# A change to a kernel

A Trainium2 kernel in raw Bass. Each change is traced through the code before it is run; then its result is given, and at the end why.

## The inputs

From the reference program:

~~~python
kernel_name = 'mk_xattn_ffn_d1_seqx_r4_0d354f'
~~~

The reference program's inputs, by name, type and shape:

~~~text
x: float32 [4, 512, 256]
ctx_1024: float32 [4, 512, 256]
mask_Bx1x1xS2_ff0: float32 [4, 1, 1, 512]
L0_xattn_W_Q: float32 [16, 256, 64]
L0_xattn_W_K: float32 [16, 256, 64]
L0_xattn_W_V: float32 [16, 256, 64]
L0_xattn_W_O: float32 [16, 64, 256]
L0_xattn_b_Q: float32 [16, 64]
L0_xattn_b_K: float32 [16, 64]
L0_xattn_b_V: float32 [16, 64]
L0_xattn_b_O: float32 [256]
L0_ffn_shared_w1: float32 [512, 256]
L0_ffn_shared_w2: float32 [256, 512]
L0_ffn_expert_w1: float32 [8, 512, 256]
L0_ffn_expert_w2: float32 [8, 256, 512]
L0_ffn_router_w: float32 [8, 256]
L0_ffn_ln_gamma: float32 [256]
L0_ffn_ln_beta: float32 [256]
~~~

## The kernel

This version passes the check below. Parts that the changes do not touch are left out, as marked.

~~~python
from contextlib import ExitStack
import concourse.bass as bass
from concourse import mybir
F32 = mybir.dt.float32
F32R = mybir.dt.float32r
ALU = mybir.AluOpType
ACT = mybir.ActivationFunctionType
AX = mybir.AxisListType
P = 128
B, S, D = 4, 512, 256
T = B * S
NT = T // P
KT = D // P
H, DH = 16, 64
HP = H // 2
QT = S // P
# ... lines 17 to 21 left out
SCALE = float(DH) ** -0.5
W8 = 1.0 / SCALE
FAR = -1e30
S_OFF = [P * i * (i + 1) // 2 for i in range(QT)]
S_W = [P * (i + 1) for i in range(QT)]
S_ALL = P * QT * (QT + 1) // 2
T_UNITS = [[0], [1, 3], [2]]
T_W = [S - P * j for j in range(QT)]
T_OFF = {0: 0, 1: T_W[0], 3: T_W[0] + T_W[1], 2: T_W[0] + T_W[1] + T_W[3]}
# ... lines 31 to 37 stand in the diff
            return ctx.enter_context(nc.sbuf_tensor(name, shape, dt))
        def sem(name):
            return ctx.enter_context(nc.semaphore(name))
        xh, xl = sb("xh", [P, KT, T], F32R), sb("xl", [P, KT, T], F32R)
        ch, cl = sb("ch", [P, KT, T], F32R), sb("cl", [P, KT, T], F32R)
        xin = sb("xin", [P, 2, QT, D])
        cin = sb("cin", [P, 2, KT, S])
        ident = sb("ident", [P, P])
        maskb = sb("maskb", [P, S])
        seen = sb("seen", [P, P])
        ignore = sb("ignore", [P, P])
        madd = sb("madd", [P, B, S_ALL])
        stats = sb("stats", [P, QT, 6])
        mv = sb("mv", [P, QT, 2])
        var_eps = sb("var_eps", [P, QT])
        neg_half = sb("neg_half", [P, QT])
# ... lines 54 to 60 stand in the diff
        NSB = 4
        sc = sb("sc", [P, NSB, S_ALL])
        mx = sb("mx", [P, NSB, QT])
        nm = sb("nm", [P, NSB, QT])
        rs = sb("rs", [P, NSB, QT])
        rc = sb("rc", [P, NSB, QT])
        ph, pl = sb("ph", [P, 2, S_ALL], F32R), sb("pl", [P, 2, S_ALL], F32R)
        zz = sb("zz", [P, 2, S])
        sps = ctx.enter_context(nc.psum_tensor("sps", [P, 3, 512], F32))
        tps = ctx.enter_context(nc.psum_tensor("tps", [P, 2, 512], F32))
        zps = ctx.enter_context(nc.psum_tensor("zps", [P, 512], F32))
        pps = ctx.enter_context(nc.psum_tensor("pps", [P, 2, 512], F32))
        SB_ = [(0, 0), (0, P), (1, 0), (2, 0)]
# ... lines 74 to 103 stand in the diff
                    sp.wait_ge(s_xt, b - 1)
# ... lines 105 to 129 stand in the diff
            pool.wait_ge(s_gp, 3)
            pool.affine_select(out=seen[:], in_=seen[:], compare_op=ALU.is_ge, fill=0.0, base=0,
                               pattern=[[-1, P]], channel_multiplier=1).then_inc(s_gp, 1)
            pool.affine_select(out=ignore[:], in_=ignore[:], compare_op=ALU.is_ge, fill=W8 * IGNORE, base=0,
                               pattern=[[-1, P]], channel_multiplier=1).then_inc(s_gp, 1)
            for b in range(B):
                k = b % 2
                pool.wait_ge(s_ve, b + 1)
                pool.tensor_tensor(rstd[:], var_eps[:], neg_half[:], ALU.pow).then_inc(s_rstd, 1)
# ... lines 139 to 146 stand in the diff
                pool.wait_ge(s_gp, 5 + 8 * b + 4)
                for i in range(QT):
                    dg = madd[:, b, S_OFF[i] + P * i:S_OFF[i] + P * (i + 1)]
# ... lines 150 to 172 stand in the diff
                    pe.wait_ge(s_xl, b)
                for kt in range(KT):
                    for t in range(QT):
                        last = pe.transpose(pps[:, kt, t * P:(t + 1) * P], xin[:, b % 2, t, kt * P:(kt + 1) * P], ident[:])
                last.then_inc(s_xt, 1)
# ... lines 178 to 262 stand in the diff
                cols = slice(b * S, (b + 1) * S)
                act.wait_ge(s_cin[b % 2], 16 * (b // 2 + 1))
# ... lines 265 to 323 stand in the diff
                for k in range(2):
                    dve.memset(buf[DH:P, k, 0, :].bitcast(F32), 0.0).then_inc(s_zero, 1)
                    dve.memset(buf[0:DH, k, 1, :].bitcast(F32), 0.0).then_inc(s_zero, 1)
            for b in range(B):
# ... lines 328 to 334 left out
                dve.tensor_scalar(var_eps[:], mv[:, :, 1], EPS, None, ALU.add).then_inc(s_ve, 1)
                dve.wait_ge(s_rstd, b + 1)
                for t in range(QT):
                    dve.tensor_scalar(xin[:, b % 2, t, :], xin[:, b % 2, t, :], mv[:, t, 0:1], rstd[:, t:t + 1],
                                      ALU.subtract, ALU.mult).then_inc(s_xn, 1)
                dve.wait_ge(s_xh, b + 1)
# ... lines 341 to 420 stand in the diff
        ht = ctx.enter_context(nc.sbuf_tensor("ht", [P, KT, T], F32))
        gate = ctx.enter_context(nc.sbuf_tensor("gate", [P, B, QT, NE + 1], F32))
        router(nc, ap, zt, x2, ht, gate)
        expert_loop(nc, ap, x2, ht, gate, out)
def router(nc, ap, zt, x2, ht, gate):
    ctx = ExitStack()
    with ctx:
        def sb(name, shape, dt=F32):
            return ctx.enter_context(nc.sbuf_tensor(name, shape, dt))
        def sem(name):
            return ctx.enter_context(nc.semaphore(name))
        ident = sb("ident2", [P, P])
# ... lines 433 to 438 stand in the diff
        hs = sb("hs", [P, KT, S])
        stats = sb("stats2", [P, QT, 6])
        mv = sb("mv2", [P, QT, 2])
# ... lines 442 to 447 left out
        ops = ctx.enter_context(nc.psum_tensor("ops", [P, 2, 512], F32))
        hps = ctx.enter_context(nc.psum_tensor("hps", [P, 2, 512], F32))
        rps = ctx.enter_context(nc.psum_tensor("rps", [P, QT, NE], F32))
        r_in, r_gp, r_x = sem("r_in"), sem("r_gp"), sem("r_x")
# ... lines 452 to 457 stand in the diff
             r_log: 1, r_e: 1, r_ez: 1, r_res: 4, r_h: 1}
        def at(turn, s, k):
            return turn * C[s] + (C[s] + k)
# ... lines 461 to 467 stand in the diff
                sp.dma_start(xg[:], ap["x"].rearrange("(b t p) d -> b p t d", b=B, p=P)[b]).then_inc(r_x, 16)
                zv = zt.rearrange("h p (b t q) -> b t p h q", b=B, q=P)
                for t in range(QT):
                    sp.wait_ge(r_o, at(b, r_o, max(t - 1, 0)))
                    sp.dma_start(zs[:, t % 2], zv[b, t]).then_inc(r_z[t % 2], 16)
        @block.gpsimd
        def _(pool):
            for s, c in C.items():
                pool.sem_inc(s, c)
# ... lines 477 to 479 left out
            for b in range(B):
                pool.memset(gate[:, b, :, 0:1], 1.0).then_inc(r_gp, 1)
            with pool.Fori(0, B) as b:
                for k in range(2):
                    pool.wait_ge(r_ve, at(b, r_ve, k + 1))
# ... lines 485 to 494 stand in the diff
                    last.then_inc(r_o, 1)
                pe.wait_ge(r_h, at(b, r_h, 1))
                pe.wait_ge(r_hc, at(b, r_hc, 0))
                for kt in range(KT):
                    for t in range(QT):
                        last = pe.transpose(hps[:, kt, t * P:(t + 1) * P], hg[:, t, kt * P:(kt + 1) * P], ident[:])
                last.then_inc(r_ht, 1)
                pe.wait_ge(r_hc, at(b, r_hc, 1))
                pe.wait_ge(r_ez, at(b, r_ez, 0))
                for t in range(QT):
                    for kt in range(KT):
                        last = pe.matmul(rps[:, t, :], hs[:, kt, t * P:(t + 1) * P], wr[:, kt, :], start=(kt == 0), stop=(kt == 1))
                last.then_inc(r_log, 1)
        @block.scalar
        def _(act):
            with act.Fori(0, B) as b:
                act.wait_ge(r_ht, at(b, r_ht, 1))
                act.wait_ge(r_log, at(b, r_log, 0))
                act.activation(hs[:], hps[:], ACT.Copy).then_inc(r_hc, 1)
                act.wait_ge(r_hc, at(b, r_hc, 1))
                act.activation(ht[:].rearrange("p k (b n) -> p k b n", b=B)[:, :, b, :], hs[:], ACT.Copy).then_inc(r_hd, 1)
                act.wait_ge(r_e, at(b, r_e, 1))
# ... lines 517 to 524 stand in the diff
                    count[0] += 1
                    ins.then_inc(r_dve, 1)
                    dve.wait_ge(r_dve, at(b, r_dve, count[0]))
                def row(k):
                    return rows[:, k:k + 1, :].to_broadcast([P, QT, D])
                def norm(src, dst, k):
                    for t in range(QT):
                        link(dve.bn_stats(stats[:, t, :], src[:, t, :]))
                    dve.sem_inc(r_passed, 1)
                    for t in range(QT):
                        link(dve.bn_aggr(mv[:, t, :], stats[:, t, :]))
                        dve.sem_inc(r_passed, 1)
                    dve.tensor_scalar(ve[:], mv[:, :, 1], EPS, None, ALU.add).then_inc(r_ve, 1)
                    dve.wait_ge(r_pow, at(b, r_pow, k + 1))
                    for t in range(QT):
                        link(dve.tensor_scalar(dst[:, t, :], src[:, t, :], mv[:, t, 0:1], rstd[:, t:t + 1],
                                               ALU.subtract, ALU.mult))
# ... lines 542 to 553 left out
                mx, em, es, ix, pr = (tiny[:, n] for n in range(5))
# ... lines 555 to 572 left out
def expert_loop(nc, ap, x2, ht, gate, out):
    ctx = ExitStack()
    with ctx:
        def sb(name, shape, dt=F32):
            return ctx.enter_context(nc.sbuf_tensor(name, shape, dt))
        def sem(name):
            return ctx.enter_context(nc.semaphore(name))
# ... lines 580 to 588 left out
        sps = ctx.enter_context(nc.psum_tensor("sps3", [P, 2, 512], F32))
        fps = ctx.enter_context(nc.psum_tensor("fps", [P, 4, 512], F32))
        yps = ctx.enter_context(nc.psum_tensor("yps", [P, 2, 512], F32))
# ... lines 592 to 594 left out
        C = {e_w: 32, e_dve: 9, e_abs: 2, e_sum: 1, e_t: 1, e_f: 16, e_g: 16, e_y: 16, e_ym: 16, e_acc: 16}
        def at(turn, s, k):
            return turn * C[s] + (C[s] + k)
# ... lines 598 to 613 left out
        def _(pe):
            pe.wait_ge(e_one, 1)
            with pe.Fori(0, NE + 1) as e:
# ... lines 617 to 627 left out
                for c in range(B):
                    for j in range(FT):
                        pe.wait_ge(e_g, at(e, e_g, max(4 * c + j - 3, 0)))
                        for kt in range(KT):
                            last = pe.matmul(fps[:, j, :], t1[:, kt, j * P:(j + 1) * P], ht[:, kt, c * S:(c + 1) * S],
# ... lines 633 to 635 left out
                    for t in range(QT):
                        n = 4 * c + t
                        pe.wait_ge(e_ym, at(e, e_ym, max(n - 1, 0)))
                        for j in range(FT):
                            last = pe.matmul(yps[:, n % 2, 0:D], g[:, c % 2, j, t * P:(t + 1) * P], t2[:, j, :],
# ... lines 641 to 651 left out
        def _(dve):
            with dve.Fori(0, NE + 1) as e:
# ... lines 654 to 673 left out
                link(dve.scalar_tensor_tensor(out=a2[:], in0=w2[:], scalar=-1.0, in1=hb2, op0=ALU.mult, op1=ALU.is_gt))
                dve.tensor_tensor(t2[:], t2[:], a2[:], ALU.subtract).then_inc(e_t, 1)
                for n in range(NT):
# ... lines 677 to 680 left out
                    dve.scalar_tensor_tensor(out=y[:, n % 2, :], in0=yps[:, n % 2, 0:D], scalar=gate[:, c, t, bass.ds(e, 1)],
                                             in1=s2b[:], op0=ALU.mult, op1=ALU.mult).then_inc(e_ym, 1)
                    dve.wait_ge(e_ym, at(e, e_ym, n + 1))
                    dve.tensor_tensor(x2[:, c, t, :], x2[:, c, t, :], y[:, n % 2, :], ALU.add).then_inc(e_acc, 1)
def kernel(**inputs):
    import numpy as _np
    import concourse.bacc as _bacc
    from concourse import mybir as _mybir
    from concourse.bass_utils import run_bass_kernel_spmd as _run
    a = {k: _np.asarray(v) for k, v in inputs.items()}
# ... lines 691 to 704 stand in the diff
        "w1": c(_np.concatenate([a[ffn + "shared_w1"][None], a[ffn + "expert_w1"]]).reshape(NE + 1, F, KT, P).transpose(0, 3, 2, 1)),
        "w2": c(_np.concatenate([a[ffn + "shared_w2"][None], a[ffn + "expert_w2"]]).reshape(NE + 1, D, FT, P).transpose(0, 3, 2, 1)),
        "wr": c(a[ffn + "router_w"].reshape(NE, KT, P).transpose(2, 1, 0)),
    }
    nc = _bacc.Bacc("TRN2", target_bir_lowering=False, num_devices=1)
# ... lines 710 to 716 stand in the diff
~~~

## The check

Each version is built for the chip and then run in the instruction-level simulator with its race detector on. The run must end, and the outputs must be finite and agree with the reference within bounds. A version can fail by a data race, a semaphore race, a deadlock, NaN or inf, wrong values, a read of memory that it has not written, or a refusal by the build. The simulator fills memory that was never written with NaN and refuses most reads of bytes that still belong to an earlier tile.

## Change 1, to the kernel above

~~~diff
--- before.py
+++ after.py
@@ -31,7 +31,7 @@
 def wait_alone(eng, s, value, passed):
     eng.wait_ge(s, value)
     eng.sem_inc(passed, 1)
-def attention(nc, x, ctx_t, mask, wkqv, bqkv, ident_d, zt):
+def attention(nc, x, ctx_t, mask, wkqv, bkq_d, ident_d, zt):
     ctx = ExitStack()
     with ctx:
         def sb(name, shape, dt=F32):
@@ -54,7 +54,8 @@
         rstd = sb("rstd", [P, QT])
         wraw = sb("wraw", [P, 3, KT, P])
         wh, wl = sb("wh", [P, 3, KT, P], F32R), sb("wl", [P, 3, KT, P], F32R)
-        bias = sb("bias", [P, 2, 4])
+        bias = sb("bias", [P, HP, 2])
+        bkq = sb("bkq", [P, 2])
         kh, kl = sb("kh", [P, 2, S], F32R), sb("kl", [P, 2, S], F32R)
         qh, ql = sb("qh", [P, 2, 2, S], F32R), sb("ql", [P, 2, 2, S], F32R)
         vv = sb("vv", [P, 2, QT, 2, 2 * DH], F32R)
@@ -74,30 +75,51 @@
         s_const = sem("s_const")
         s_xin = [sem(f"s_xin{k}") for k in range(2)]
         s_cin = [sem(f"s_cin{k}") for k in range(2)]
-        s_w, s_bias = sem("s_w"), [sem("s_bias0"), sem("s_bias1")]
-        s_zero = sem("s_zero")
-        s_gp = sem("s_gp")
+        s_zero, s_gp, s_tab, passed = sem("s_zero"), sem("s_gp"), sem("s_tab"), sem("passed")
         s_bn, s_agg, s_ve, s_rstd, s_xn = (sem(n) for n in ("s_bn", "s_agg", "s_ve", "s_rstd", "s_xn"))
         s_xt, s_xh, s_xl, s_chi, s_clo = (sem(n) for n in ("s_xt", "s_xh", "s_xl", "s_chi", "s_clo"))
-        s_tab = sem("s_tab")
-        s_wh, s_wl = sem("s_wh"), sem("s_wl")
+        s_wkq, s_wv, s_skq, s_sv = (sem(n) for n in ("s_wkq", "s_wv", "s_skq", "s_sv"))
         s_proj, s_hi, s_lo = sem("s_proj"), sem("s_hi"), sem("s_lo")
         s_sc, s_dg, s_max, s_nm, s_exp, s_rc, s_nrm = (sem(n) for n in ("s_sc", "s_dg", "s_max", "s_nm", "s_exp", "s_rc", "s_nrm"))
         s_t, s_ph, s_pl, s_z, s_zc, s_za = (sem(n) for n in ("s_t", "s_ph", "s_pl", "s_z", "s_zc", "s_za"))
         s_zo = [sem("s_zo0"), sem("s_zo1")]
-        passed = sem("passed")
         NH = 2 * B
-        C = {s_w: 16, s_bias[0]: 16, s_wh: 1, s_wl: 1,
-             s_proj: 3 * B, s_hi: 4 * B, s_lo: 4 * B, s_sc: 3 * NH, s_dg: 2 * NH, s_max: 4 * NH, s_nm: NH,
-             s_exp: 4 * NH, s_rc: NH, s_nrm: 4 * NH, s_t: 3 * NH, s_ph: 3 * NH, s_pl: 3 * NH,
-             s_z: NH, s_zc: NH, s_za: NH, s_zo[0]: 16 * B // 2, s_zo[1]: 16 * B // 2}
+        C = {s_wkq: 16, s_wv: 16, s_skq: 3, s_sv: 2, s_proj: 3 * B, s_hi: 4 * B, s_lo: 4 * B,
+             s_sc: 3 * NH, s_dg: 2 * NH, s_max: 4 * NH, s_nm: NH, s_exp: 4 * NH, s_rc: NH, s_nrm: 4 * NH,
+             s_t: 3 * NH, s_ph: 3 * NH, s_pl: 3 * NH, s_z: NH, s_zc: NH, s_za: NH,
+             s_zo[0]: 16 * B // 2, s_zo[1]: 16 * B // 2}
         def at(turn, s, k):
             return turn * C[s] + (C[s] + k)
-        steps = range(-4, NH)
+        K_, Q_, V_ = 0, 1, 2
+        def unit(which, u):
+            return 3 * (u - 1) if which == V_ else 3 * (u - 3) + 1 + which
+        def split(index):
+            return 4 * (index // 3) + (1, 2, 4)[index % 3] + (index < unit(V_, -1))
+        def projected(index):
+            return index + 1 + (index < unit(V_, -1))
+        START = dict(C)
+        START[s_proj] += unit(K_, 0) + 1
+        START[s_hi] += 4 * (unit(K_, 0) // 3) + 1 + 1
+        START[s_lo] = START[s_hi]
+        def step_projections(k, last):
+            which = (K_, Q_) if k % 2 else (V_,)
+            u = (k + 5) // 2 if k % 2 else (k + 2) // 2
+            return [(w, u) for w in which if 0 <= u < (B if last else B + 3)]
+        def schedule(eng, step):
+            for k in range(-5, 0):
+                step(0, k, False)
+            with eng.Fori(0, HP - 1) as hp:
+                for k in range(NH):
+                    step(hp, k, False)
+            for k in range(NH):
+                step(HP - 1, k, True)
+        def head(n, last):
+            return 0 <= n < (NH if last else NH + 3)
         block = ctx.enter_context(nc.Block())
         @block.sync
         def _(sp):
             sp.dma_start(ident[:], ident_d).then_inc(s_const, 16)
+            sp.dma_start(bias[:], bkq_d).then_inc(s_const, 16)
             for b in range(B):
                 k = b % 2
                 if b >= 2:
@@ -105,25 +127,32 @@
                     sp.wait_ge(s_clo, b - 1)
                 sp.dma_start(xin[:, k], x[b * S:(b + 1) * S, :].rearrange("(t p) d -> p t d", p=P)).then_inc(s_xin[k], 16)
                 sp.dma_start(cin[:, k], ctx_t[:, :, b * S:(b + 1) * S]).then_inc(s_cin[k], 16)
+                if b == 0:
+                    sp.dma_start(wraw[:, 0:2], wkqv[0, :, 0:2]).then_inc(s_wkq, 16)
+                    sp.dma_start(wraw[:, 2], wkqv[0, :, 2]).then_inc(s_wv, 16)
             for b in range(B):
                 if b:
                     sp.wait_ge(s_tab, b)
                 sp.dma_start(maskb[:], mask[b]).then_inc(s_const, 16)
-                sp.wait_ge(s_const, 16 * (b + 2))
-            with sp.Fori(0, HP) as hp:
-                sp.wait_ge(s_wl, at(hp, s_wl, 0))
-                sp.dma_start(wraw[:], wkqv[hp]).then_inc(s_w, 16)
-                sp.wait_ge(s_za, at(hp, s_za, 0))
-                sp.dma_start(bias[:, 0], bqkv[hp]).then_inc(s_bias[0], 16)
+                sp.wait_ge(s_const, 16 * (b + 3))
+            def turn(hp, last):
+                if not last:
+                    sp.wait_ge(s_skq, at(hp, s_skq, C[s_skq]))
+                    sp.dma_start(wraw[:, 0:2], wkqv[hp + 1, :, 0:2]).then_inc(s_wkq, 16)
+                    sp.wait_ge(s_sv, at(hp, s_sv, C[s_sv]))
+                    sp.dma_start(wraw[:, 2], wkqv[hp + 1, :, 2]).then_inc(s_wv, 16)
                 for u in range(B):
                     sp.wait_ge(s_za, at(hp, s_za, 2 * u + 2))
                     sp.dma_start(zt[hp, :, u * S:(u + 1) * S], zz[:, u % 2]).then_inc(s_zo[u % 2], 16)
+            with sp.Fori(0, HP - 1) as hp:
+                turn(hp, False)
+            turn(HP - 1, True)
             for k in range(2):
                 sp.wait_ge(s_zo[k], C[s_zo[k]] * (HP + 1))
         @block.gpsimd
         def _(pool):
-            for s, c in C.items():
-                pool.sem_inc(s, c)
+            for s in C:
+                pool.sem_inc(s, START[s])
             pool.memset(seen[:], 1.0).then_inc(s_gp, 1)
             pool.memset(ignore[:], 0.0).then_inc(s_gp, 1)
             pool.memset(neg_half[:], -0.5).then_inc(s_gp, 1)
@@ -139,8 +168,26 @@
                 pool.wait_ge(s_chi, b + 1)
                 pool.tensor_tensor(cl[:, :, b * S:(b + 1) * S], cin[:, k], ch[:, :, b * S:(b + 1) * S].bitcast(F32),
                                    ALU.subtract).then_inc(s_clo, 1)
+            def split_kq(turn, version):
+                wait_alone(pool, s_wkq, at(turn, s_wkq, 16 * (version + 1)), passed)
+                if version:
+                    wait_alone(pool, s_lo, at(turn, s_lo, split(unit(Q_, B - 1))), passed)
+                pool.tensor_copy(bkq[:], bias[:, turn + version, 0:2]).then_inc(s_skq, 1)
+                pool.tensor_copy(wh[:, 0:2], wraw[:, 0:2]).then_inc(s_skq, 1)
+                pool.wait_ge(s_skq, at(turn, s_skq, C[s_skq] * version + 2))
+                pool.tensor_tensor(wl[:, 0:2], wraw[:, 0:2], wh[:, 0:2].bitcast(F32), ALU.subtract).then_inc(s_skq, 1)
+            def split_v(turn, version):
+                wait_alone(pool, s_wv, at(turn, s_wv, 16 * (version + 1)), passed)
+                if version:
+                    wait_alone(pool, s_proj, at(turn, s_proj, projected(unit(V_, B - 1))), passed)
+                pool.tensor_copy(wh[:, 2], wraw[:, 2]).then_inc(s_sv, 1)
+                pool.wait_ge(s_sv, at(turn, s_sv, C[s_sv] * version + 1))
+                pool.tensor_tensor(wl[:, 2], wraw[:, 2], wh[:, 2].bitcast(F32), ALU.subtract).then_inc(s_sv, 1)
+            pool.wait_ge(s_const, 32)
+            split_kq(0, 0)
+            split_v(0, 0)
             for b in range(B):
-                pool.wait_ge(s_const, 16 * (b + 2))
+                pool.wait_ge(s_const, 16 * (b + 3))
                 for i in range(QT):
                     pool.tensor_scalar(madd[:, b, S_OFF[i]:S_OFF[i] + S_W[i]], maskb[:, 0:S_W[i]], W8, None,
                                        ALU.mult).then_inc(s_gp, 1)
@@ -150,23 +197,12 @@
                     pool.tensor_tensor(dg, dg, ignore[:], ALU.add).then_inc(s_gp, 1)
                 pool.wait_ge(s_gp, 5 + 8 * b + 8)
                 pool.sem_inc(s_tab, 1)
-            with pool.Fori(0, HP) as hp:
-                def nrm(n):
-                    wait_alone(pool, s_rc, at(hp, s_rc, n + 1), passed)
-                    for i in range(QT):
-                        e = sc[:, n % NSB, S_OFF[i]:S_OFF[i] + S_W[i]]
-                        pool.tensor_scalar(e, e, rc[:, n % NSB, i:i + 1], None, ALU.mult).then_inc(s_nrm, 1)
-                pool.wait_ge(s_w, at(hp, s_w, 16))
-                wait_alone(pool, s_proj, at(hp, s_proj, 0), passed)
-                pool.tensor_copy(wh[:], wraw[:]).then_inc(s_wh, 1)
-                pool.wait_ge(s_wh, at(hp, s_wh, 1))
-                pool.tensor_tensor(wl[:], wraw[:], wh[:].bitcast(F32), ALU.subtract).then_inc(s_wl, 1)
-                for k in steps:
-                    if 0 <= k + 1 < NH:
-                        nrm(k + 1)
+            with pool.Fori(0, HP - 1) as hp:
+                split_kq(hp, 1)
+                split_v(hp, 1)
         @block.tensor
         def _(pe):
-            pe.wait_ge(s_const, 16)
+            pe.wait_ge(s_const, 32)
             for b in range(B):
                 pe.wait_ge(s_xn, 4 * (b + 1))
                 if b:
@@ -178,85 +214,80 @@
             pe.wait_ge(s_xl, B)
             pe.wait_ge(s_clo, B)
             pe.wait_ge(s_zero, 8)
-            with pe.Fori(0, HP) as hp:
-                def project(u, which):
-                    n = 3 * u + which
-                    before = n - 2
-                    done = {0: 1, 1: 3, 2: 4}
-                    if before >= 0:
-                        pe.wait_ge(s_lo, at(hp, s_lo, 4 * (before // 3) + done[before % 3]))
-                    else:
-                        pe.wait_ge(s_lo, at(hp, s_lo, 0))
-                    dst = pps[:, n % 2, :]
-                    cols = slice(u * S, (u + 1) * S)
-                    if which < 2:
-                        a, al = (ch, cl) if which == 0 else (xh, xl)
-                        g = 0
-                        for kt in range(KT):
-                            for w_, a_ in ((wh, a), (wh, al), (wl, a)):
-                                last = pe.matmul(dst, w_[:, which, kt, :], a_[:, kt, cols], start=(g == 0), stop=(g == 5))
-                                g += 1
-                    else:
-                        for t in range(QT):
-                            g = 0
-                            tc_ = slice(u * S + t * P, u * S + (t + 1) * P)
-                            for kt in range(KT):
-                                for w_, a_ in ((wh, ch), (wl, ch), (wh, cl)):
-                                    last = pe.matmul(dst[:, t * P:(t + 1) * P], a_[:, kt, tc_], w_[:, 2, kt, :],
-                                                     start=(g == 0), stop=(g == 5))
-                                    g += 1
-                    last.then_inc(s_proj, 1)
-                def scores(n):
-                    u, s = n // 2, n % 2
-                    pe.wait_ge(s_lo, at(hp, s_lo, 4 * u + 3))
-                    for i in range(QT):
-                        bank, col = SB_[i]
-                        if i != 1:
-                            left = 4 * (n - 1) + (2, 2, 3, 4)[i]
-                            pe.wait_ge(s_max, at(hp, s_max, max(left, 0)))
-                        dst = sps[:, bank, col:col + S_W[i]]
-                        qs = slice(i * P, (i + 1) * P)
-                        for g, (a, k_) in enumerate(((qh, kh), (qh, kl), (ql, kh))):
-                            last = pe.matmul(dst, a[:, u % 2, s, qs], k_[:, u % 2, 0:S_W[i]], start=(g == 0), stop=(g == 2))
-                        if i != 0:
-                            last.then_inc(s_sc, 1)
-                def turn_probs(n):
-                    pe.wait_ge(s_nrm, at(hp, s_nrm, 4 * n + 4))
-                    for m, unit in enumerate(T_UNITS):
-                        g = 3 * n + m
-                        pe.wait_ge(s_pl, at(hp, s_pl, max(g - 1, 0)))
-                        col = 0
-                        for j in unit:
-                            for i in range(j, QT):
-                                last = pe.transpose(tps[:, g % 2, col:col + P],
-                                                    sc[:, n % NSB, S_OFF[i] + j * P:S_OFF[i] + (j + 1) * P], ident[:])
-                                col += P
-                        last.then_inc(s_t, 1)
-                def values(n):
-                    u, s = n // 2, n % 2
-                    pe.wait_ge(s_za, at(hp, s_za, max(n, 0)))
-                    if s == 0:
-                        pe.wait_ge(s_lo, at(hp, s_lo, 4 * u + 4))
-                    pe.wait_ge(s_pl, at(hp, s_pl, 3 * n + 3))
-                    for g, (j, p_) in enumerate((j, p_) for j in range(QT) for p_ in (ph, pl)):
-                        last = pe.matmul(zps[:, j * P:S], vv[:, u % 2, j, s, :], p_[:, n % 2, T_OFF[j]:T_OFF[j] + T_W[j]],
-                                         start=(g == 0), stop=(g == 7))
-                    last.then_inc(s_z, 1)
-                pe.wait_ge(s_wl, at(hp, s_wl, 1))
-                for k in steps:
-                    if k >= 0:
-                        turn_probs(k)
-                    if 0 <= k + 2 < NH:
-                        scores(k + 2)
-                    if k >= 0:
-                        values(k)
-                    u, odd = (k + 4) // 2, (k + 4) % 2
-                    if u < B:
-                        if odd:
-                            project(u, 2)
-                        else:
-                            project(u, 0)
-                            project(u, 1)
+            def project(turn, which, u):
+                n = unit(which, u)
+                if which == K_ and u in (0, B):
+                    pe.wait_ge(s_skq, at(turn, s_skq, C[s_skq] * (u // B + 1)))
+                if which == V_ and u in (0, B):
+                    pe.wait_ge(s_sv, at(turn, s_sv, C[s_sv] * (u // B + 1)))
+                if u:
+                    pe.wait_ge(s_lo, at(turn, s_lo, split(n - 2)))
+                dst = pps[:, n % 2, :]
+                u %= B
+                if which == V_:
+                    for t in range(QT):
+                        tokens = slice(u * S + t * P, u * S + (t + 1) * P)
+                        terms = [(a_[:, kt, tokens], w_[:, V_, kt, :]) for kt in range(KT)
+                                 for a_, w_ in ((ch, wh), (ch, wl), (cl, wh))]
+                        for g, (a_, w_) in enumerate(terms):
+                            last = pe.matmul(dst[:, t * P:(t + 1) * P], a_, w_, start=(g == 0), stop=(g == len(terms) - 1))
+                else:
+                    high_in, low_in = (ch, cl) if which == K_ else (xh, xl)
+                    tokens = slice(u * S, (u + 1) * S)
+                    terms = [(w_[:, which, kt, :], a_[:, kt, tokens]) for kt in range(KT)
+                             for w_, a_ in ((wh, high_in), (wh, low_in), (wl, high_in))]
+                    for g, (w_, a_) in enumerate(terms):
+                        last = pe.matmul(dst, w_, a_, start=(g == 0), stop=(g == len(terms) - 1))
+                last.then_inc(s_proj, 1)
+            def scores(turn, n):
+                u, s = n // 2, n % 2
+                if s == 0:
+                    pe.wait_ge(s_lo, at(turn, s_lo, split(unit(Q_, u))))
+                for i in range(QT):
+                    bank, col = SB_[i]
+                    if i != 1:
+                        pe.wait_ge(s_max, at(turn, s_max, 4 * (n - 1) + (2, 2, 3, 4)[i]))
+                    dst = sps[:, bank, col:col + S_W[i]]
+                    queries = slice(i * P, (i + 1) * P)
+                    terms = ((qh, kh), (qh, kl), (ql, kh))
+                    for g, (q_, k_) in enumerate(terms):
+                        last = pe.matmul(dst, q_[:, u % 2, s, queries], k_[:, u % 2, 0:S_W[i]],
+                                         start=(g == 0), stop=(g == len(terms) - 1))
+                    if i != 0:
+                        last.then_inc(s_sc, 1)
+            def turn_probs(turn, n):
+                pe.wait_ge(s_nrm, at(turn, s_nrm, 4 * n + 4))
+                for m, tiles in enumerate(T_UNITS):
+                    g = 3 * n + m
+                    pe.wait_ge(s_pl, at(turn, s_pl, g - 1))
+                    col = 0
+                    for j in tiles:
+                        for i in range(j, QT):
+                            last = pe.transpose(tps[:, g % 2, col:col + P],
+                                                sc[:, n % NSB, S_OFF[i] + j * P:S_OFF[i] + (j + 1) * P], ident[:])
+                            col += P
+                    last.then_inc(s_t, 1)
+            def values(turn, n):
+                u, s = n // 2, n % 2
+                pe.wait_ge(s_za, at(turn, s_za, n))
+                if s == 0:
+                    pe.wait_ge(s_lo, at(turn, s_lo, split(unit(V_, u))))
+                pe.wait_ge(s_pl, at(turn, s_pl, 3 * n + 3))
+                terms = [(j, p_) for j in range(QT) for p_ in (ph, pl)]
+                for g, (j, p_) in enumerate(terms):
+                    last = pe.matmul(zps[:, j * P:S], vv[:, u % 2, j, s, :], p_[:, n % 2, T_OFF[j]:T_OFF[j] + T_W[j]],
+                                     start=(g == 0), stop=(g == len(terms) - 1))
+                last.then_inc(s_z, 1)
+            def step(turn, k, last_turn):
+                if k >= 0:
+                    turn_probs(turn, k)
+                for which, u in step_projections(k, last_turn):
+                    project(turn, which, u)
+                if k >= 0:
+                    values(turn, k)
+                if head(k + 3, last_turn):
+                    scores(turn, k + 3)
+            schedule(pe, step)
         @block.scalar
         def _(act):
             for b in range(B):
@@ -265,59 +296,52 @@
                 act.activation(ch[:, :, cols], cin[:, b % 2], ACT.Copy).then_inc(s_chi, 1)
                 act.wait_ge(s_xt, b + 1)
                 act.activation(xh[:, :, cols], pps[:, :, :], ACT.Copy).then_inc(s_xh, 1)
-            with act.Fori(0, HP) as hp:
-                def high(u, which):
-                    n = 3 * u + which
-                    act.wait_ge(s_proj, at(hp, s_proj, n + 1))
-                    src = pps[:, n % 2, :]
-                    if which == 0:
-                        act.wait_ge(s_sc, at(hp, s_sc, max(3 * (2 * u - 2), 0)))
-                        act.activation(kh[:, u % 2, :], src, ACT.Identity, bias=bias[:, 0, 1:2]).then_inc(s_hi, 1)
-                    elif which == 1:
-                        for s in range(2):
-                            rows = slice(s * DH, (s + 1) * DH)
-                            act.activation(qh[rows, u % 2, s, :], src[rows, :], ACT.Identity,
-                                           bias=bias[rows, 0, 0:1]).then_inc(s_hi, 1)
-                    else:
-                        act.wait_ge(s_z, at(hp, s_z, max(2 * u - 2, 0)))
-                        act.activation(vv[:, u % 2, :, :, 0:DH], src.rearrange("p (t s d) -> p t s d", t=QT, s=2),
-                                       ACT.Copy).then_inc(s_hi, 1)
-                def exps(n):
-                    act.wait_ge(s_nm, at(hp, s_nm, n + 1))
-                    for i in range(QT):
-                        e = sc[:, n % NSB, S_OFF[i]:S_OFF[i] + S_W[i]]
-                        act.activation(e, e, ACT.Exp, bias=nm[:, n % NSB, i:i + 1], scale=SCALE,
-                                       accum_out=rs[:, n % NSB, i:i + 1]).then_inc(s_exp, 1)
-                def probs_high(n):
-                    act.wait_ge(s_z, at(hp, s_z, max(n - 1, 0)))
-                    for m, unit in enumerate(T_UNITS):
-                        g = 3 * n + m
-                        act.wait_ge(s_t, at(hp, s_t, g + 1))
-                        w = sum(T_W[j] for j in unit)
-                        o = T_OFF[unit[0]]
-                        act.activation(ph[:, n % 2, o:o + w], tps[:, g % 2, 0:w], ACT.Copy).then_inc(s_ph, 1)
-                def z_copy(n):
-                    u, s = n // 2, n % 2
-                    rows = slice(s * DH, (s + 1) * DH)
-                    act.wait_ge(s_z, at(hp, s_z, n + 1))
-                    if s == 0:
-                        act.wait_ge(s_zo[u % 2], at(hp, s_zo[u % 2], max(16 * (u // 2), 0)))
-                    act.activation(zz[rows, u % 2, :], zps[0:DH, :], ACT.Identity, bias=bias[rows, 0, 2:3]).then_inc(s_zc, 1)
-                act.wait_ge(s_bias[0], at(hp, s_bias[0], 16))
-                for k in steps:
-                    if k >= 0:
-                        probs_high(k)
-                    if 0 <= k + 2 < NH:
-                        exps(k + 2)
-                    if k >= 0:
-                        z_copy(k)
-                    u, odd = (k + 4) // 2, (k + 4) % 2
-                    if u < B:
-                        if odd:
-                            high(u, 2)
-                        else:
-                            high(u, 0)
-                            high(u, 1)
+            def high(turn, which, u):
+                n = unit(which, u)
+                act.wait_ge(s_proj, at(turn, s_proj, projected(n)))
+                src = pps[:, n % 2, :]
+                if which == K_:
+                    act.wait_ge(s_sc, at(turn, s_sc, 3 * (2 * u - 2)))
+                    act.activation(kh[:, u % 2, :], src, ACT.Identity, bias=bkq[:, K_:K_ + 1]).then_inc(s_hi, 1)
+                elif which == Q_:
+                    for s in range(2):
+                        rows = slice(s * DH, (s + 1) * DH)
+                        act.activation(qh[rows, u % 2, s, :], src[rows, :], ACT.Identity,
+                                       bias=bkq[rows, Q_:Q_ + 1]).then_inc(s_hi, 1)
+                else:
+                    act.wait_ge(s_z, at(turn, s_z, 2 * u - 2))
+                    act.activation(vv[:, u % 2, :, :, 0:DH], src.rearrange("p (t s d) -> p t s d", t=QT, s=2),
+                                   ACT.Copy).then_inc(s_hi, 1)
+            def exps(turn, n):
+                act.wait_ge(s_nm, at(turn, s_nm, n + 1))
+                for i in range(QT):
+                    e = sc[:, n % NSB, S_OFF[i]:S_OFF[i] + S_W[i]]
+                    act.activation(e, e, ACT.Exp, bias=nm[:, n % NSB, i:i + 1], scale=SCALE,
+                                   accum_out=rs[:, n % NSB, i:i + 1]).then_inc(s_exp, 1)
+            def probs_high(turn, n):
+                act.wait_ge(s_z, at(turn, s_z, n - 1))
+                for m, tiles in enumerate(T_UNITS):
+                    g = 3 * n + m
+                    act.wait_ge(s_t, at(turn, s_t, g + 1))
+                    w, o = sum(T_W[j] for j in tiles), T_OFF[tiles[0]]
+                    act.activation(ph[:, n % 2, o:o + w], tps[:, g % 2, 0:w], ACT.Copy).then_inc(s_ph, 1)
+            def z_copy(turn, n):
+                u, s = n // 2, n % 2
+                rows = slice(s * DH, (s + 1) * DH)
+                act.wait_ge(s_z, at(turn, s_z, n + 1))
+                if s == 0:
+                    act.wait_ge(s_zo[u % 2], at(turn, s_zo[u % 2], 16 * (u // 2)))
+                act.activation(zz[rows, u % 2, :], zps[0:DH, :], ACT.Copy).then_inc(s_zc, 1)
+            def step(turn, k, last_turn):
+                if k >= 0:
+                    probs_high(turn, k)
+                if head(k + 1, last_turn):
+                    exps(turn, k + 1)
+                for which, u in step_projections(k, last_turn):
+                    high(turn, which, u)
+                if k >= 0:
+                    z_copy(turn, k)
+            schedule(act, step)
         @block.vector
         def _(dve):
             for buf in (qh, ql):
@@ -341,80 +365,76 @@
                 cols = slice(b * S, (b + 1) * S)
                 dve.tensor_tensor(xl[:, :, cols], pps[:, :, :], xh[:, :, cols].bitcast(F32), ALU.subtract).then_inc(s_xl, 1)
             dve.wait_ge(s_tab, B)
-            with dve.Fori(0, HP) as hp:
-                def low(u, which):
-                    n = 3 * u + which
-                    src = pps[:, n % 2, :]
-                    if which == 0:
-                        dve.wait_ge(s_hi, at(hp, s_hi, 4 * u + 1))
-                        dve.scalar_tensor_tensor(out=kl[:, u % 2, :], in0=src, scalar=bias[:, 0, 1:2],
-                                                 in1=kh[:, u % 2, :].bitcast(F32), op0=ALU.add, op1=ALU.subtract).then_inc(s_lo, 1)
-                    elif which == 1:
-                        dve.wait_ge(s_hi, at(hp, s_hi, 4 * u + 3))
-                        for s in range(2):
-                            rows = slice(s * DH, (s + 1) * DH)
-                            dve.scalar_tensor_tensor(out=ql[rows, u % 2, s, :], in0=src[rows, :], scalar=bias[rows, 0, 0:1],
-                                                     in1=qh[rows, u % 2, s, :].bitcast(F32), op0=ALU.add,
-                                                     op1=ALU.subtract).then_inc(s_lo, 1)
-                    else:
-                        dve.wait_ge(s_hi, at(hp, s_hi, 4 * u + 4))
-                        dve.tensor_tensor(vv[:, u % 2, :, :, DH:2 * DH], src.rearrange("p (t s d) -> p t s d", t=QT, s=2),
-                                          vv[:, u % 2, :, :, 0:DH].bitcast(F32), ALU.subtract).then_inc(s_lo, 1)
-                def masked_max(n):
-                    u = n // 2
-                    dve.wait_ge(s_t, at(hp, s_t, max(3 * (n - NSB + 1), 0)))
-                    dve.wait_ge(s_sc, at(hp, s_sc, 3 * n + 1))
-                    dg = sps[:, 0, 0:2 * 256].rearrange("p (a c) -> p a c", a=2)[:, :, 0:P]
-                    sb2 = seen[:].rearrange("p (a c) -> p a c", a=1).to_broadcast([P, 2, P])
-                    dve.tensor_tensor(dg, dg, sb2, ALU.mult).then_inc(s_dg, 1)
-                    wait_alone(dve, s_dg, at(hp, s_dg, 2 * n + 1), passed)
-                    for i in range(QT):
-                        if i == 2:
-                            dve.wait_ge(s_sc, at(hp, s_sc, 3 * n + 3))
-                            dg = sps[:, 1:3, :].rearrange("p a c -> p (a c)")[:, 256:256 + 640 + P]
-                            dg = bass.AP(dg.tensor, dg.offset, [list(dg.ap[0]), [640, 2], [1, P]])
-                            dve.tensor_tensor(dg, dg, sb2, ALU.mult).then_inc(s_dg, 1)
-                            wait_alone(dve, s_dg, at(hp, s_dg, 2 * n + 2), passed)
-                        bank, col = SB_[i]
-                        dve.tensor_tensor_reduce(out=sc[:, n % NSB, S_OFF[i]:S_OFF[i] + S_W[i]],
-                                                 in0=sps[:, bank, col:col + S_W[i]],
-                                                 in1=madd[:, u, S_OFF[i]:S_OFF[i] + S_W[i]],
-                                                 scale=1.0, scalar=-3.0e38, op0=ALU.add, op1=ALU.max,
-                                                 accum_out=mx[:, n % NSB, i:i + 1]).then_inc(s_max, 1)
-                    dve.wait_ge(s_max, at(hp, s_max, 4 * n + 4))
-                    dve.tensor_scalar(nm[:, n % NSB, :], mx[:, n % NSB, :], -SCALE, None, ALU.mult).then_inc(s_nm, 1)
-                def recip(n):
-                    dve.wait_ge(s_exp, at(hp, s_exp, 4 * n + 4))
-                    dve.reciprocal(rc[:, n % NSB, :], rs[:, n % NSB, :]).then_inc(s_rc, 1)
-                def probs_low(n):
-                    for m, unit in enumerate(T_UNITS):
-                        g = 3 * n + m
-                        dve.wait_ge(s_ph, at(hp, s_ph, g + 1))
-                        w = sum(T_W[j] for j in unit)
-                        o = T_OFF[unit[0]]
-                        dve.tensor_tensor(pl[:, n % 2, o:o + w], tps[:, g % 2, 0:w], ph[:, n % 2, o:o + w].bitcast(F32),
-                                          ALU.subtract).then_inc(s_pl, 1)
-                def z_add(n):
-                    u, s = n // 2, n % 2
-                    rows = slice(s * DH, (s + 1) * DH)
-                    dve.wait_ge(s_zc, at(hp, s_zc, n + 1))
-                    dve.tensor_tensor(zz[rows, u % 2, :], zps[DH:P, :], zz[rows, u % 2, :], ALU.add).then_inc(s_za, 1)
-                for k in steps:
-                    if 0 <= k + 1 < NH:
-                        recip(k + 1)
-                    if k >= 0:
-                        probs_low(k)
-                    if 0 <= k + 2 < NH:
-                        masked_max(k + 2)
-                    if k >= 0:
-                        z_add(k)
-                    u, odd = (k + 4) // 2, (k + 4) % 2
-                    if u < B:
-                        if odd:
-                            low(u, 2)
-                        else:
-                            low(u, 0)
-                            low(u, 1)
+            seen2 = seen[:].rearrange("p (a c) -> p a c", a=1).to_broadcast([P, 2, P])
+            def low(turn, which, u):
+                n = unit(which, u)
+                src = pps[:, n % 2, :]
+                dve.wait_ge(s_hi, at(turn, s_hi, split(n)))
+                if which == K_:
+                    dve.scalar_tensor_tensor(out=kl[:, u % 2, :], in0=src, scalar=bkq[:, K_:K_ + 1],
+                                             in1=kh[:, u % 2, :].bitcast(F32), op0=ALU.add, op1=ALU.subtract).then_inc(s_lo, 1)
+                elif which == Q_:
+                    for s in range(2):
+                        rows = slice(s * DH, (s + 1) * DH)
+                        dve.scalar_tensor_tensor(out=ql[rows, u % 2, s, :], in0=src[rows, :], scalar=bkq[rows, Q_:Q_ + 1],
+                                                 in1=qh[rows, u % 2, s, :].bitcast(F32), op0=ALU.add,
+                                                 op1=ALU.subtract).then_inc(s_lo, 1)
+                else:
+                    dve.tensor_tensor(vv[:, u % 2, :, :, DH:2 * DH], src.rearrange("p (t s d) -> p t s d", t=QT, s=2),
+                                      vv[:, u % 2, :, :, 0:DH].bitcast(F32), ALU.subtract).then_inc(s_lo, 1)
+            def masked_max(turn, n):
+                u = (n // 2) % B
+                dve.wait_ge(s_t, at(turn, s_t, 3 * (n - NSB + 1)))
+                dve.wait_ge(s_sc, at(turn, s_sc, 3 * n + 1))
+                dg = sps[:, 0, 0:2 * 256].rearrange("p (a c) -> p a c", a=2)[:, :, 0:P]
+                dve.tensor_tensor(dg, dg, seen2, ALU.mult).then_inc(s_dg, 1)
+                wait_alone(dve, s_dg, at(turn, s_dg, 2 * n + 1), passed)
+                for i in range(QT):
+                    if i == 2:
+                        dve.wait_ge(s_sc, at(turn, s_sc, 3 * n + 3))
+                        dg = sps[:, 1:3, :].rearrange("p a c -> p (a c)")[:, 256:256 + 640 + P]
+                        dg = bass.AP(dg.tensor, dg.offset, [list(dg.ap[0]), [640, 2], [1, P]])
+                        dve.tensor_tensor(dg, dg, seen2, ALU.mult).then_inc(s_dg, 1)
+                        wait_alone(dve, s_dg, at(turn, s_dg, 2 * n + 2), passed)
+                    bank, col = SB_[i]
+                    dve.tensor_tensor_reduce(out=sc[:, n % NSB, S_OFF[i]:S_OFF[i] + S_W[i]],
+                                             in0=sps[:, bank, col:col + S_W[i]],
+                                             in1=madd[:, u, S_OFF[i]:S_OFF[i] + S_W[i]],
+                                             scale=1.0, scalar=-3.0e38, op0=ALU.add, op1=ALU.max,
+                                             accum_out=mx[:, n % NSB, i:i + 1]).then_inc(s_max, 1)
+                dve.wait_ge(s_max, at(turn, s_max, 4 * n + 4))
+                dve.tensor_scalar(nm[:, n % NSB, :], mx[:, n % NSB, :], -SCALE, None, ALU.mult).then_inc(s_nm, 1)
+            def normalise(turn, n):
+                dve.wait_ge(s_exp, at(turn, s_exp, 4 * n + 4))
+                dve.reciprocal(rc[:, n % NSB, :], rs[:, n % NSB, :]).then_inc(s_rc, 1)
+                dve.wait_ge(s_rc, at(turn, s_rc, n + 1))
+                for i in range(QT):
+                    e = sc[:, n % NSB, S_OFF[i]:S_OFF[i] + S_W[i]]
+                    dve.tensor_scalar(e, e, rc[:, n % NSB, i:i + 1], None, ALU.mult).then_inc(s_nrm, 1)
+            def probs_low(turn, n):
+                for m, tiles in enumerate(T_UNITS):
+                    g = 3 * n + m
+                    dve.wait_ge(s_ph, at(turn, s_ph, g + 1))
+                    w, o = sum(T_W[j] for j in tiles), T_OFF[tiles[0]]
+                    dve.tensor_tensor(pl[:, n % 2, o:o + w], tps[:, g % 2, 0:w], ph[:, n % 2, o:o + w].bitcast(F32),
+                                      ALU.subtract).then_inc(s_pl, 1)
+            def z_add(turn, n):
+                u, s = n // 2, n % 2
+                rows = slice(s * DH, (s + 1) * DH)
+                dve.wait_ge(s_zc, at(turn, s_zc, n + 1))
+                dve.tensor_tensor(zz[rows, u % 2, :], zps[DH:P, :], zz[rows, u % 2, :], ALU.add).then_inc(s_za, 1)
+            def step(turn, k, last_turn):
+                if k >= 0:
+                    probs_low(turn, k)
+                if head(k + 2, last_turn):
+                    masked_max(turn, k + 2)
+                if head(k + 1, last_turn):
+                    normalise(turn, k + 1)
+                for which, u in step_projections(k, last_turn):
+                    low(turn, which, u)
+                if k >= 0:
+                    z_add(turn, k)
+            schedule(dve, step)
 def experts(nc, ap, zt, out):
     with ExitStack() as ctx:
         x2 = ctx.enter_context(nc.sbuf_tensor("x2", [P, B, QT, D], F32))
@@ -433,6 +453,8 @@
         wo = sb("wo", [P, HP, D])
         rows = sb("rows", [P, 3, D])
         wr = sb("wr", [P, KT, NE])
+        bv = sb("bv", [P, HP])
+        bvw = sb("bvw", [P, HP, P])
         zs = sb("zs", [P, 2, HP, P])
         xg = sb("xg", [P, QT, D])
         hg = sb("hg", [P, QT, D])
@@ -452,6 +474,7 @@
         r_z = [sem("r_z0"), sem("r_z1")]
         r_o, r_dve, r_ve, r_pow, r_ht, r_hc, r_hd, r_log, r_e, r_ez = (sem(n) for n in (
             "r_o", "r_dve", "r_ve", "r_pow", "r_ht", "r_hc", "r_hd", "r_log", "r_e", "r_ez"))
+        r_bv, r_bo = sem("r_bv"), sem("r_bo")
         r_res, r_h, r_passed = sem("r_res"), sem("r_h"), sem("r_passed")
         NLINK = 38
         C = {r_x: 16, r_z[0]: 32, r_z[1]: 32, r_o: 4, r_dve: NLINK, r_ve: 2, r_pow: 2, r_ht: 1, r_hc: 1, r_hd: 1,
@@ -461,7 +484,7 @@
         block = ctx.enter_context(nc.Block())
         @block.sync
         def _(sp):
-            for d, s in ((ident, "ident"), (wo, "wo"), (rows, "rows"), (wr, "wr")):
+            for d, s in ((ident, "ident"), (wo, "wo"), (rows, "rows"), (wr, "wr"), (bv, "bv")):
                 sp.dma_start(d[:], ap[s]).then_inc(r_in, 16)
             with sp.Fori(0, B) as b:
                 sp.wait_ge(r_h, at(b, r_h, 0))
@@ -485,10 +508,16 @@
                     pool.tensor_tensor(rstd[:], ve[:], neg_half[:], ALU.pow).then_inc(r_pow, 1)
         @block.tensor
         def _(pe):
-            pe.wait_ge(r_in, 64)
+            pe.wait_ge(r_in, 80)
+            pe.wait_ge(r_bv, 1)
+            for h in range(HP):
+                last = pe.matmul(ops[:, 1, 0:D], bvw[:, h, :], wo[:, h, :], start=(h == 0), stop=(h == HP - 1))
+            last.then_inc(r_bo, 1)
             with pe.Fori(0, B) as b:
                 for t in range(QT):
                     pe.wait_ge(r_z[t % 2], at(b, r_z[t % 2], 16 * (t // 2 + 1)))
+                    if t == 1:
+                        pe.wait_ge(r_bv, 2)
                     pe.wait_ge(r_res, at(b, r_res, max(t - 1, 0)))
                     for h in range(HP):
                         last = pe.matmul(ops[:, t % 2, 0:D], zs[:, t % 2, h, :], wo[:, h, :], start=(h == 0), stop=(h == HP - 1))
@@ -517,8 +546,12 @@
                 act.activation(small[:, 1], small[:, 0], ACT.Exp).then_inc(r_ez, 1)
         @block.vector
         def _(dve):
-            dve.wait_ge(r_in, 64)
+            dve.wait_ge(r_in, 80)
             dve.wait_ge(r_gp, 1 + NE + B)
+            dve.tensor_copy(bvw[:], bv[:].rearrange("p (h o) -> p h o", o=1).to_broadcast([P, HP, P])).then_inc(r_bv, 1)
+            dve.wait_ge(r_bo, 1)
+            dve.tensor_tensor(rows[:, 0, :], rows[:, 0, :], ops[:, 1, 0:D], ALU.add).then_inc(r_bv, 1)
+            dve.wait_ge(r_bv, 2)
             with dve.Fori(0, B) as b:
                 count = [0]
                 def link(ins):
@@ -691,14 +724,15 @@
     c = _np.ascontiguousarray
     wkqv = _np.stack([a[f"L0_xattn_W_{n}"] for n in "KQV"])
     wkqv = wkqv.reshape(3, HP, 2, KT, P, DH).transpose(1, 4, 0, 3, 2, 5)
-    bqkv = _np.stack([a[f"L0_xattn_b_{n}"] for n in "QKVV"]).reshape(4, HP, P).transpose(1, 2, 0)
+    bkq = _np.stack([a[f"L0_xattn_b_{n}"] for n in "KQ"]).reshape(2, HP, P).transpose(2, 1, 0)
     ffn = "L0_ffn_"
     arrays = {
         "x": c(a["x"].reshape(T, D)),
         "ctx_t": c(a["ctx_1024"].reshape(T, KT, P).transpose(2, 1, 0)),
         "mask": c(_np.broadcast_to(a["mask_Bx1x1xS2_ff0"].reshape(B, 1, S), (B, P, S))),
         "wkqv": c(wkqv.reshape(HP, P, 3, KT, P)),
-        "bqkv": c(bqkv),
+        "bkq": c(bkq),
+        "bv": c(a["L0_xattn_b_V"].reshape(HP, P).T),
         "ident": _np.eye(P, dtype=_np.float32),
         "wo": c(a["L0_xattn_W_O"].reshape(HP, P, D).transpose(1, 0, 2)),
         "rows": c(_np.broadcast_to(_np.stack([a["L0_xattn_b_O"], a[ffn + "ln_gamma"], a[ffn + "ln_beta"]]), (P, 3, D))),
@@ -710,7 +744,7 @@
     ap = {n: nc.dram_tensor(f"in_{n}", v.shape, _mybir.dt.from_np(v.dtype), kind="ExternalInput").ap() for n, v in arrays.items()}
     out = nc.dram_tensor("out", (T, D), _mybir.dt.float32, kind="ExternalOutput").ap()
     zt = nc.dram_tensor("zt", (HP, P, T), _mybir.dt.float32, kind="Internal").ap()
-    attention(nc, ap["x"], ap["ctx_t"], ap["mask"], ap["wkqv"], ap["bqkv"], ap["ident"], zt)
+    attention(nc, ap["x"], ap["ctx_t"], ap["mask"], ap["wkqv"], ap["bkq"], ap["ident"], zt)
     experts(nc, ap, zt, out)
     r = _run(nc, [{f"in_{n}": v for n, v in arrays.items()}], core_ids=[0])
     return _np.asarray(r.results[0]["out"]).reshape(B, S, D)
~~~

### Trace

1. Hunks in diff order.
- Parameter `bqkv` becomes `bkq_d`. `bias` is now [P, HP, 2] and `bkq` [P, 2] is new.
- Semaphores `s_wkq, s_wv, s_skq, s_sv` replace `s_w, s_bias, s_wh, s_wl`. New index helpers `unit/split/projected`, a `START` table, and a pipeline that crosses head-pair turns.
- Sync: the bias load counts on `s_const`; `wraw` loads are split into K/Q and V and run one turn ahead.
- Pool: starts from `START`; `split_kq`/`split_v` are added; normalisation leaves.
- PE, ACT, DVE: `schedule` with steps -5..-1, seven loop turns, one static last turn. `pps`, `sps`, `tps`, `zps`, `sc` are touched. DVE gains `normalise`. `z_copy` loses its V bias.
- Router: `bv`, `bvw`, `r_bv`, `r_bo`, a matmul into `ops[:, 1]`, an add into `rows[:, 0]`. `r_in` target 80.
- Host arrays `bkq`, `bv`.

2. Projection numbering, B=4. Step -5 gives K0=-8, Q0=-7; step -4 would give V with u=-1, skipped; step -3 K1=-5, Q1=-4; step -2 V0=-3; step -1 K2=-2, Q2=-1; step 0 V1=0; step 1 K3=1, Q3=2; step 2 V2=3; step 3 K4=4, Q4=5; step 4 V3=6; steps 5 to 7 K5, Q5=7, 8, V4=9, K6, Q6=10, 11. Next turn starts with V1 = 12-12 = 0. Twelve per turn matches `s_proj: 3 * B`.

3. Does `START` fit the skipped index -6? `START[s_proj]` = 12-8+1 = 5. `projected(-8)` = -6, target 6: met by the first increment. `projected(-5)` = -4, target 8: the third. V1: target 13, after K0, Q0, K1, Q1, V0, K2, Q2, V1, eight from 5. Exact.

4. `s_hi`/`s_lo`: START = 16+4*(-3)+2 = 6. `split(-8)` = -12+2+1 = -9, target 7. `split(-7)` = -7, target 9 (Q counts two). `split(-5)` = -6, target 10; Q1 12; V0 13; K2 14; Q2 16; V1 17. All agree with increments in order.

5. Is a `pps` bank overwritten early? Bank is n%2. K0 and Q0 skip the wait, but PE has passed `s_xl >= B`, so the transposes' readers are finished. Q1 (n=-4, bank 0) waits on `split(-6)` = -7, target 9: Q0 low done, hence K0 low, bank 0's last user. Later waits name n-2, same bank. ACT then DVE on one bank are ordered by `dve.wait_ge(s_hi, ... split(n))`, which includes both Q increments. No collision.

6. Weight handover. Prologue: `s_wkq` gets 16 from Pool and 16 from the DMA, which may land in either order. Can the Pool wait pass on the wrong one? Its target is 16+16 = 32 and nothing else adds before Sync passes `s_skq >= 6`, so both are needed. `s_skq`: 3, then `bkq` and `wh` copies give 5 (the wait is 3+0+2), then 6. PE's K0 waits for 6. The same holds for `s_sv`: 2, 3, 4.

7. Loop, turn 0: Sync sees `s_skq` 6, loads pair 1. Pool waits `s_wkq` 48 = 16+16+16, then `s_lo` at split(2)=4, i.e. Q3 low done in step 1. That retires PE reads of `wh/wl[:, 0:2]` and ACT and DVE reads of `bkq`. K4 in step 3 waits for `s_skq` 3+6 = 9, the value after that split. V: Pool waits for projected(6)=7, V3 from step 4; V4 in step 6 waits for `s_sv` 6. Each need points to an earlier step, so no cycle. Turn 6 loads pair 7 and `bias[:, hp+1]` reaches index 7 of 8. The last turn takes `u < B`, asking for nothing more.

8. `s_const`: ident and bias make 32. Could a mask load fill a 32 wait while bias is pending? Sync issues the mask after `s_xt`/`s_clo` waits for b=3, and PE's transposes come only after its own 32. The first mask brings 48 and Pool waits for `16 * (b + 3)` = 48. Closed.

9. Key, query and value buffers, u%2. K high waits for `s_sc` 3*(2u-2): K2 needs heads 0 and 1 scored, steps -3 and -2; K2 is step -1. K3 needs heads 0..3; head 3 is scored in step 0. K4 needs 0..5, the last in step 2, K4 is step 3. V2 needs `s_z` 2, values through head 1, and sits in step 2. Q follows the K wait on in-order ACT. Across a turn, B and NH are even, so parity holds.

10. Head pipeline at step k: PE transposes k, values k, scores k+3; ACT exps k+1; DVE max k+2, then normalise k+1. PE turns k after DVE normalised it in step k-1. `masked_max(k+2)` needs scores from PE step k-1. `exps(k+1)` needs `s_nm` from DVE step k-1. `normalise(k+1)` needs exps after `probs_high(k)`, which needs PE's leading transposes. `scores(k+3)` needs the max of k+2, issued before normalise. Besides the weights, PE's projection in a step waits only for lows of earlier steps. No loop of waits appears. Heads 8..10 of a turn are 0..2 of the next, whose loop begins at 3.

11. `sc` slot reuse, n%4: `s_t` at 3*(n-3) means head n-4 is transposed, which implies its normalisation, exp, `nm` and `rc` reads finished. `rc` is read as a scalar on the same engine that wrote it; the Trainium skill's VectorE page warns that this is stale without a semaphore, and `dve.wait_ge(s_rc, ... n + 1)` supplies it. `madd` uses `(n // 2) % B`, correct for heads 8..10.

12. `zz`: `s_zo[u % 2]` starts at 32, two stores per turn; u=0 waits for the previous turn, u=2 for 16 more. Sync's final wait of 32*9 matches START plus eight turns. Negative counts such as `at(0, s_max, -2)` = 30 sit below START 32.

13. Bias algebra. Host order is "KQ" for `bkq` and index K_=0 is used for K, Q_=1 for Q; `wkqv` is also K, Q, V. Rows of probabilities sum to one, so adding b_V to z equals adding b_V·W_O to the output row. `bv` is [p, hp] with p = s*DH+d, the layout of `wo`. `bvw` broadcasts over 128 columns, giving that row on every partition; `rows[:, 0]` is b_O.

14. Router order: `bvw` written, `r_bv` 1, PE matmul, `r_bo` 1, DVE adds with one PSUM input, `r_bv` 2, DVE waits before the loop. PE overwrites bank 1 at t=1 only after `r_bv` 2; t=0 uses bank 0, so the simultaneous DVE read is of another bank. Five loads make 80. Pool's router preamble is partly omitted, so a wait there cannot be judged.

15. Space: attention grows by about 40 bytes and the router by about 4.1 KiB, with far smaller buffers than attention. PSUM is unchanged at 8 banks in attention.

16. Nothing traced fails. The riskiest new access is Pool's overwrite of `bkq` and `wh/wl[:, 0:2]` for the next pair while projections continue; `s_lo` at `split(unit(Q_, B - 1))`, with PE's `s_skq` wait at u=B, closes it. The unordered start increment beside the first weight DMA is a small remaining risk. The forecast is a pass.

Verdict before the run: it passes the check (chance of passing: 88 in 100).

### Result

The version failed with a data race.

~~~text
PsumBankConflict: PSUM bank conflict (core 0): Activation READ(pps) and the earlier PE WRITE(pps) both use PSUM bank 7, partitions 0-31, and nothing orders them: the earlier instruction is PE instruction #69 and engine Activation is only synchronized with PE instructions through #50.
Prior Instruction I-397 :  PE Matmult wait:S[s_sv]>=4 out=[dt.float32@pps_set+512:[[1024, 128], [1, 128]]] in=[dt.float32r@wh_set+512:[[768, 128], [1, 128]], dt.float32r@ch_set:[[4096, 128], [1, 128]]] start_tensor_calc=True stop_tensor_calc=False tile_size=(128, 128) tile_position=(0, 0) 
Current Instruction I-1499 : ACT Activation wait:S[s_sc]>=24 out=[dt.float32r@kh_set+512:[[1024, 128], [1, 512]]] in=[dt.float32@pps_set+512:[[1024, 128], [1, 512]], dt.float32@bkq_set:[[2, 128], [1, 1]], 1, 0] func=ActivationFunctionType.Identity  update:S[s_hi]++1
~~~

## Trying a fix

The message sets a PE write by V's `Matmult` (its wait is `s_sv>=4`, output `pps_set+512`) against an Activation read of the same bank into `kh_set+512`. ACT's `s_sc>=24` is `at(0, s_sc, 3*(2u-2))` with u=1, so the reader is K1's `high`. K1 is n=-5 and V0 is n=-3; both use `pps` bank 1. In `project`, the changed line `if u:` skips the `s_lo` wait for every unit with u=0, V0 included. PE therefore goes from Q1 to V0 once `s_sv` is 4, with K1 perhaps unread. Only K0 and Q0 are first uses of their banks. The repair must make V0 wait for K1's low split: `split(-5)` = -6, target 10. PE, the overwriting engine, has to wait. K and V from u=1 on already do.

~~~diff
--- before.py
+++ after.py
@@ -221,5 +221,5 @@
                 if which == V_ and u in (0, B):
                     pe.wait_ge(s_sv, at(turn, s_sv, C[s_sv] * (u // B + 1)))
-                if u:
+                if u or which == V_:
                     pe.wait_ge(s_lo, at(turn, s_lo, split(n - 2)))
                 dst = pps[:, n % 2, :]
~~~

From START 6, the lows of K0, Q0 and K1 bring `s_lo` to 7, 9 and 10, so V0 starts only after ACT and DVE have left bank 1. K1's split needs nothing from V0: its `s_sc` target 24 is met by the start value, so no deadlock arises. No count or space changes. The remaining risk is a fault behind this one, in the turn crossing or the router's left-out preamble; the printed waits there recount correctly. Chance of passing: 88 in 100.

The patched version deadlocked.

~~~text
DeadlockException: Deadlock detected!
simulate(): machine quiescent with 45 timeline(s) still parked — deadlock:
  core 0 I-1351: parked on DeviceAcquire { device: Engine { engine: PE, component: WAIT_STAGE }, role: OTHER, parts: DeviceParts { mask: 65535, mode: 0 } }
  core 0 I-1351: parked on SemWait { wait: SyncWait { sync_type: semaphore, id: 125, ant_name: Some("s_lo"), wait_mode: sem_ge_imm, wait_value: Some(134), wait_reg: None }, receive_overhead_ns: 29 }
  core 0 I-1352: parked on DeviceAcquire { device: Engine { engine: PE, component: WAIT_STAGE }, role: OTHER, parts: DeviceParts { mask: 65535, mode: 0 } }
  core 0 I-1353: parked on DeviceAcquire { device: Engine { engine: PE, component: WAIT_STAGE }, role: OTHER, parts: DeviceParts { mask: 65535, mode: 0 } }
[cut]
~~~

### A second try, on top of the first

The run no longer reports the bank conflict; a fault that it hid now shows in the printed part of the cut message. PE is parked on `s_lo` at 134, which is 7*16+16+6: `split(4)` in the last turn. V3 (n=6) asks for it as n-2, K4's low. `step_projections` leaves K4 and Q4 out of the last turn, so `s_lo` stops at 133 after V2. `projected(6)` = 7 and `split(6)` = 9 would fail ACT, DVE and `values` next, where the counts reach only 5 and 6. The trace counted twelve units per turn and missed this. The last V3 must take the next free index, 4: `projected(4)` = 5, `split(4)` = 6, bank 0 kept, and n-2 names Q3, that bank's last user. Added increments could instead arrive before V2 completes.

~~~diff
--- before.py
+++ after.py
@@ -92,5 +92,7 @@
             return turn * C[s] + (C[s] + k)
         K_, Q_, V_ = 0, 1, 2
-        def unit(which, u):
+        def unit(which, u, turn=None):
+            if which == V_ and u == B - 1 and isinstance(turn, int) and turn == HP - 1:
+                return unit(K_, B)
             return 3 * (u - 1) if which == V_ else 3 * (u - 3) + 1 + which
         def split(index):
@@ -216,5 +218,5 @@
             pe.wait_ge(s_zero, 8)
             def project(turn, which, u):
-                n = unit(which, u)
+                n = unit(which, u, turn)
                 if which == K_ and u in (0, B):
                     pe.wait_ge(s_skq, at(turn, s_skq, C[s_skq] * (u // B + 1)))
@@ -272,5 +274,5 @@
                 pe.wait_ge(s_za, at(turn, s_za, n))
                 if s == 0:
-                    pe.wait_ge(s_lo, at(turn, s_lo, split(unit(V_, u))))
+                    pe.wait_ge(s_lo, at(turn, s_lo, split(unit(V_, u, turn))))
                 pe.wait_ge(s_pl, at(turn, s_pl, 3 * n + 3))
                 terms = [(j, p_) for j in range(QT) for p_ in (ph, pl)]
@@ -298,5 +300,5 @@
                 act.activation(xh[:, :, cols], pps[:, :, :], ACT.Copy).then_inc(s_xh, 1)
             def high(turn, which, u):
-                n = unit(which, u)
+                n = unit(which, u, turn)
                 act.wait_ge(s_proj, at(turn, s_proj, projected(n)))
                 src = pps[:, n % 2, :]
@@ -368,5 +370,5 @@
             seen2 = seen[:].rearrange("p (a c) -> p a c", a=1).to_broadcast([P, 2, P])
             def low(turn, which, u):
-                n = unit(which, u)
+                n = unit(which, u, turn)
                 src = pps[:, n % 2, :]
                 dve.wait_ge(s_hi, at(turn, s_hi, split(n)))
~~~

In the last turn V1, K3, Q3, V2 and V3 bring `s_proj` to 5 and `s_hi` and `s_lo` to 1, 2, 4, 5 and 6, which are now the targets asked for. All three engines choose `pps` bank 0 for V3. Loop turns and the prologue keep their indices, as does Pool's `split_v`. The test relies on the loop variable not being a Python int. A hidden fault in the router, which has not yet been reached, is the main remaining risk. Chance of passing: 87 in 100.

The patched version passed the check.

The run confirms that the two patches together pass; no run tested the second without the first, and the patched version was not run on a chip. They cure both faults. Only V0's unsafe overlap with K1's read is given up. In the first forecast, "the printed waits there recount correctly" was false: V3's did not. In the second cause, "must take the next free index" is too strong: `split` and `projected` could drop K4 and Q4 from their last-turn counts, V3 keeping index 6, with PE's wait naming Q3.

## Why change 1 failed

A projection bank may be rewritten only after its previous user's low split, and that user follows from `n % 2`, not from `u`. Before the change, V0 had `before` = 0 and waited for K0's low half in every turn; the low half follows `s_hi`, so it covered ACT's read too.

The second rule: a wait's target must be a count that the increments really issued reach, those of earlier turns included; it may not count a unit that is never run, unless the start value allows for it. The old loop ran all twelve projections in every turn, so its targets were always reached.

A chip would be exposed to the first fault too. The Trainium skill's PSUM page says a TensorE write and a ScalarE read on one bank and quadrant are not arbitrated, raise an error and can return wrong data. Even without overlap in time, K1 could be lost. Chip behaviour is not run.

The trace in hindsight. Step 5 went wrong. It checked Q1 and then wrote "Later waits name n-2, same bank", without evaluating `if u:` for V0. Step 2 had already listed K1=-5 and V0=-3, both odd; with u=0 for V0 the missing wait follows directly.

Step 10 is also false, on the second fault, which the first try's run showed, and the last sentence of step 7, true of the weights, passes over it. "No loop of waits appears" looks for circles, but this hang has none: V3 waits for units that the last turn never runs. Step 2's twelve units hold for the looped turns; the warm-up's seven and the last turn's five make up the other twelve, and step 3 recounted only the warm-up. The patched version gives the last V3 index 4 and ran to its end. The start-increment risk of step 16 was already answered in step 6.

To carry over. When a pipeline is carried across loop turns and its slot index is separated from the unit number, evaluate every guard such as `if u:` against the index for each warm-up unit. Then recount every semaphore target for the final turn, where units are dropped.
